# A change to a kernel

A Trainium2 kernel in Tile. Each change is traced through the code before it is run; then its result is given, and at the end why.

## The inputs

From the reference program:

~~~python
kernel_name = 'mk_gps_d2_gnn_r16_b4cb25'
~~~

The reference program's inputs, by name, type and shape:

~~~text
x: float32 [6250, 256]
src: int32 [106250]
dst: int32 [106250]
L0_gnn_W: float32 [256, 8, 32]
L0_gnn_att_src: float32 [8, 32]
L0_gnn_att_dst: float32 [8, 32]
L0_gnn_bias: float32 [256]
L0_mix_Wqkv: float32 [768, 256]
L0_mix_ln1_g: float32 [256]
L0_mix_ln1_b: float32 [256]
L0_mix_W1: float32 [256, 256]
L0_mix_b1: float32 [256]
L0_mix_W2: float32 [256, 256]
L0_mix_b2: float32 [256]
L0_mix_ln2_g: float32 [256]
L0_mix_ln2_b: float32 [256]
L0_ffn_router_w: float32 [8, 256]
L0_ffn_w1: float32 [8, 256, 256]
L0_ffn_b1: float32 [8, 256]
L0_ffn_w2: float32 [8, 256, 256]
L0_ffn_b2: float32 [8, 256]
L1_gnn_W1: float32 [4, 64, 256]
L1_gnn_a1: float32 [4, 128]
L1_gnn_W2: float32 [256, 256]
L1_gnn_a2: float32 [512]
L1_mix_W_qkv: float32 [256, 768]
L1_mix_b_qkv: float32 [768]
L1_mix_W_out: float32 [256, 256]
L1_mix_b_out: float32 [256]
L1_ffn_W1: float32 [256, 1024]
L1_ffn_b1: float32 [1024]
L1_ffn_Wg: float32 [1024, 8]
L1_ffn_bg: float32 [8]
L1_ffn_Wd: float32 [8, 1024, 256]
L1_ffn_bd: float32 [8, 256]
~~~

## The kernel

This version passes the check below. Parts that the changes do not touch are left out, as marked.

~~~python
import math
from contextlib import ExitStack
import concourse.bass as bass
import concourse.tile as tile
from concourse import mybir
from concourse._compat import with_exitstack
from concourse.masks import make_identity
F32 = mybir.dt.float32
F32R = mybir.dt.float32r
BF = mybir.dt.bfloat16
I32 = mybir.dt.int32
AF = mybir.ActivationFunctionType
ALU = mybir.AluOpType
AX = mybir.AxisListType
PSUM = bass.MemoryType.PSUM
DRAM = bass.MemoryType.DRAM
P = 128
N = 6250
D = 256
E = 106250
NB = 49
NP = NB * P
BL = N - (NB - 1) * P
NT = 18
NPC = 3
NH = NT // NPC
CAP = NT * P
TW = 264
MT = 7 * P
EC = 831
CH = [3] * 15 + [2] * 2
SC = [20, 16, 13]
SCM = max(SC)
CM = max(CH)
CW = CM * P
FM = 2
FW = FM * P
NEG = -1e30
PAD_DST = 1 << 20
AHEAD = 2
def ap_of(ap, offset, dims):
    return bass.AP(tensor=ap.tensor, offset=ap.offset + offset, ap=[list(d) for d in dims])
class Filler:
    def __init__(self):
        self.q = []
        self.first = []
        self.free = True
    def add(self, gen):
        self.q.append(gen)
    def add_first(self, gen):
        self.first.append(gen)
    def run(self, budget):
        while budget > 0 and (self.q or self.first):
            if self.first and self.free:
                for cost in self.first.pop(0):
                    budget -= abs(cost)
                continue
            try:
                cost = next(self.q[0])
                self.free = cost < 0
                budget -= abs(cost)
            except StopIteration:
                self.q.pop(0)
                self.free = True
    def drain(self):
        self.run(1e30)
@with_exitstack
def gps_kernel(ctx, tc, I, out, dbg=None):
    nc = tc.nc
    V, S_, G, TE, SP = nc.vector, nc.scalar, nc.gpsimd, nc.tensor, nc.sync
    dram = ctx.enter_context(tc.tile_pool(name="dram", bufs=1, space=DRAM))
    const = ctx.enter_context(tc.tile_pool(name="const", bufs=1))
    ps = ctx.enter_context(tc.tile_pool(name="ps", bufs=1, space=PSUM))
    def bank(tag):
        return ps.tile([P, 512], F32, tag=tag, bufs={"agg": 2, "sm": 2, "mm": 4}[tag], name=tag)
    ident = const.tile([P, P], F32, name="ident")
    make_identity(nc, ident)
    iota_row = const.tile([P, P], F32, name="iota_row")
    iota_col = const.tile([P, 1], F32, name="iota_col")
    ones = const.tile([P, P], F32, name="ones")
    V.memset(ones[:], 1.0)
    eps5 = const.tile([P, 1], F32, name="eps5")
    V.memset(eps5[:], 1e-5)
    tie = const.tile([P, 8], F32, name="tie")
    srcx = const.tile([P, NB, NT], I32, name="srcx")
    nov = const.tile([P, 1], I32, name="nov")
    keep = const.tile([P, NB], F32, name="keep")
    rel = const.tile([P, NB, NT], BF, name="rel")
    iota_bf = const.tile([P, P], BF, name="iota_bf")
    rfm = const.tile([P, NB, NT], BF, name="rfm")
    rbm = const.tile([P, NB, NT], BF, name="rbm")
    fm = const.tile([P, NB, NT], BF, name="fm")
    lm = const.tile([P, NB, NT], BF, name="lm")
    adp0 = const.tile([P, NB, 24], BF, name="adp0")
    adp1 = const.tile([P, NB, 12], BF, name="adp1")
    adp2 = const.tile([P, NB, 3], BF, name="adp2")
    mv0 = const.tile([P, NB, 2], F32, name="mv0")
    rs0 = const.tile([P, NB], F32, name="rs0")
    nm0 = const.tile([P, NB], F32, name="nm0")
    relT = dram.tile([NB, NT, P], BF, name="relT")
    rmask = dram.tile([2, NB, P], F32, name="rmask")
    dcopy = dram.tile([P, EC], I32, name="dcopy")
    table0 = dram.tile([2 * NP, TW], F32, name="table0")
    table1 = dram.tile([2 * NP, TW], F32, name="table1")
    meta = dram.tile([MT, 4], I32, name="meta")
    xmid = dram.tile([NP, D], F32, name="xmid")
    xmix = dram.tile([NP, D], F32, name="xmix")
    xn3 = [dram.tile([n * P, D], F32, name=f"xn3_{i}") for i, n in enumerate(SC)]
    xres = dram.tile([NP, D], F32, name="xres")
    ybuf = [dram.tile([(n + 7) * P, D], F32, name=f"ybuf_{i}") for i, n in enumerate(SC)]
    sp = ctx.enter_context(tc.tile_pool(name="sp", bufs=2))
    chunks = []
    for n in CH:
        chunks.append((sum(CH[:len(chunks)]), n))
    NC = len(CH)
# ... lines 116 to 123 left out
    def split(hi, lo, src):
        S_.activation(hi, src, AF.Copy)
        V.tensor_sub(lo, src, hi.bitcast(F32))
    def mm3(o, ah, al, bh, bl, start, stop):
        TE.matmul(o, ah, bh, start=start, stop=False)
        TE.matmul(o, ah, bl, start=False, stop=False)
        TE.matmul(o, al, bh, start=False, stop=stop)
    def stats(mv, x, n):
        st = sp.tile([P, CM, 6], F32, tag="bnst", bufs=2, name="bnst")
        for j in range(n):
            V.bn_stats(out=st[:, j, :], in_=x[:, j, :])
            V.bn_aggr(out=mv[:, j, :], in_=st[:, j, :])
    def rstd_of(r, nm, mv):
        S_.activation(r, mv[:, :, 1], AF.Sqrt, bias=eps5[:])
        V.reciprocal(r, r)
        V.scalar_tensor_tensor(nm, mv[:, :, 0], -1.0, r, op0=ALU.mult, op1=ALU.mult)
    def normed(o, x, r, nm, n):
        for j in range(n):
            S_.activation(o[:, j, :], x[:, j, :], AF.Identity, bias=nm[:, j:j + 1], scale=r[:, j:j + 1])
    def layernorm(o, x, n):
        mv = sp.tile([P, CM, 2], F32, tag="mv", bufs=2, name="mv")
        r = sp.tile([P, 2, CM], F32, tag="rstd", bufs=3, name="rstd")
        stats(mv, x, n)
        rstd_of(r[:, 0, :n], r[:, 1, :n], mv[:, :n])
        normed(o, x, r[:, 0], r[:, 1], n)
    def bcast_row(pool, name, src, width, q=None):
        t = pool.tile([P, width], F32, tag=name, name=name)
        (q or SP).dma_start(t[:], ap_of(src, 0, [[0, P], [1, width]]))
        return t
    def col_vec(pool, name, src, k):
        t = pool.tile([P, k], F32, tag=name, name=name)
        SP.dma_start(t[:], src.rearrange("(k p) -> p k", p=P))
        return t
    def kd(ap):
        return ap.rearrange("(k p) n -> p k n", p=P)
    def load_kd(pool, name, src, n, tag=None):
        t = pool.tile([P, 2, n], F32, tag=tag or name, name=name)
        SP.dma_start(t[:], kd(src))
        return t
    def split_w(pool, name, t, n):
        hi = pool.tile([P, 2, n], F32R, tag=name + "h", bufs=1, name=name + "h")
        lo = pool.tile([P, 2, n], F32R, tag=name + "l", bufs=1, name=name + "l")
        split(hi[:], lo[:], t)
        return hi, lo
    def fold(pool, dst, w, att, H):
        for k in range(2):
            pr = pool.tile([P, D], F32, tag="fold", name="fold")
            V.tensor_tensor(out=pr[:], in0=w[:, k, :D], in1=att[:], op=ALU.mult)
            V.tensor_reduce(out=dst[:, k, :], in_=pr[:].rearrange("p (h d) -> p h d", h=H), axis=AX.X, op=ALU.add)
    def transp(pool, name, xt, n, bufs=1, w=None):
        w = w or (CW if n > 1 else P)
        hi = pool.tile([P, 2, w], F32R, tag=name + "h", bufs=bufs, name=name + "h")
        lo = pool.tile([P, 2, w], F32R, tag=name + "l", bufs=bufs, name=name + "l")
        for k in range(2):
            pt_ = bank("mm")
            for j in range(n):
                TE.transpose(pt_[:, j * P:(j + 1) * P], xt[:, j, k * P:(k + 1) * P], ident[:])
            split(hi[:, k, :n * P], lo[:, k, :n * P], pt_[:, :n * P])
        return hi, lo
    def rows_of(ap, b0, n):
        return ap[b0 * P:(b0 + n) * P, :].rearrange("(j p) f -> p j f", p=P)
    def load_nodes(t, src, b0, n):
        if b0 + n == NB and src is I["x"]:
            V.memset(t[:, n - 1, :], 0.0)
            SP.dma_start(t[:BL, n - 1, :], src[(NB - 1) * P:N, :])
            n -= 1
        if n:
            SP.dma_start(t[:, :n], rows_of(src, b0, n))
    def bc(v, n):
        return v[:, None, :].to_broadcast([P, n, D])
    def top(c, pl, n, ntop):
        sh = [P, n, 8]
        def t_(tag, w=8):
            return sp.tile([P, CM, w], F32, tag=tag, bufs=2, name=tag)[:, :n, :]
# ... lines 198 to 231 left out
    def edge_ranges(pp):
        ir = pp.tile([P, P], I32, name="ir")
# ... lines 234 to 236 left out
        ic = pp.tile([P, 1], I32, name="ic")
# ... lines 238 to 240 left out
        d0 = pp.tile([P, 1], I32, name="d0")
        SP.dma_start(d0[:], ap_of(dst_p, 1, [[EC, P], [1, 1]]))
        SP.dma_start(dcopy[:], ap_of(dst_p, 1, [[EC, P], [1, EC]]))
        d0f = pp.tile([P, 1], F32, name="d0f")
        V.tensor_copy(d0f[:], d0[:])
        thr = pp.tile([P, P], F32, name="thr")
        V.tensor_scalar(thr[:], iota_row[:], float(P), None, op0=ALU.mult)
        lt = pp.tile([P, P], F32, name="lt")
        V.tensor_scalar(lt[:], thr[:], d0f[:, 0:1], None, op0=ALU.is_gt)
        pq = bank("sm")
        TE.matmul(pq[:P, 0:1], lt[:], ones[:, 0:1], start=True, stop=True)
        q = pp.tile([P, 1], F32, name="q")
        V.tensor_scalar(q[:], pq[:, 0:1], -1.0, 0.0, op0=ALU.add, op1=ALU.max)
        qi = pp.tile([P, 1], I32, name="qi")
        V.tensor_copy(qi[:], q[:])
        drow = pp.tile([P, EC], I32, name="drow")
        G.indirect_dma_start(out=drow[:], out_offset=None, in_=dcopy[:],
                             in_offset=bass.IndirectOffsetOnAxis(ap=qi[:, 0:1], axis=0))
        drf = pp.tile([P, EC], BF, name="drf")
        thc = pp.tile([P, 1], F32, name="thc")
        V.tensor_scalar(thc[:], iota_col[:], float(P), None, op0=ALU.mult)
        cnt = pp.tile([P, 1], F32, name="cnt")
        V.tensor_scalar(drf[:], drow[:], thc[:, 0:1], None, op0=ALU.is_lt)
        V.tensor_reduce(out=cnt[:], in_=drf[:], axis=AX.X, op=ALU.add)
        ptr = pp.tile([P, 1], F32, name="ptr")
        V.scalar_tensor_tensor(ptr[:], q[:], float(EC), cnt[:], op0=ALU.mult, op1=ALU.add)
        pt_ = bank("sm")
        TE.transpose(pt_[:1, :P], ptr[:, 0:1], ident[:])
        ptri = pp.tile([1, P], I32, name="ptri")
        V.tensor_copy(ptri[:], pt_[:1, :P])
        ptrf = pp.tile([1, P], F32, name="ptrf")
        V.tensor_copy(ptrf[:], pt_[:1, :P])
        pb = bank("sm")
        TE.matmul(pb[:, :P], ones[0:1, :], ptrf[:], start=True, stop=True)
        c = pp.tile([P, NB + 1], F32, name="c")
        V.tensor_copy(c[:], pb[:, :NB + 1])
        n_ = pp.tile([P, NB], F32, name="n_")
        V.tensor_sub(n_[:], c[:, 1:], c[:, :NB])
        V.tensor_scalar(keep[:], n_[:], float(CAP), None, op0=ALU.is_le)
        ni = pp.tile([P, NB], I32, name="ni")
# ... lines 281 to 283 left out
        k_ = pp.tile([P, NB], F32, name="k_")
        V.tensor_mul(k_[:], n_[:], keep[:])
        V.tensor_sub(n_[:], n_[:], k_[:])
        end = pp.tile([P, NB], F32, name="end")
# ... lines 288 to 290 left out
        mi = pp.tile([P, 7, 4], I32, name="mi")
        mt = pp.tile([P, 4], F32, name="mt")
        for k in range(7):
# ... lines 294 to 298 left out
            eq = pp.tile([P, 2, NB], F32, tag="eq", bufs=2, name="eq")
            for j, v in enumerate((n_[:], c[:, :NB])):
                V.scalar_tensor_tensor(eq[:, j, :], iota_row[:, :NB], mt[:, 2:3], v, op0=ALU.is_equal, op1=ALU.mult)
            se = pp.tile([P, 2], F32, tag="se", bufs=2, name="se")
# ... lines 303 to 308 left out
        zero = pp.tile([P, TW], F32, name="zero")
        V.memset(zero[:], 0.0)
        for t in (table0, table1):
            S_.dma_start(t[NP:].rearrange("(p j) w -> p j w", p=P), zero[:, None, :].to_broadcast([P, NB, TW]))
        return ptri
    def edge_loads(pp, ptri):
        dsth = pp.tile([P, NB, NT + 2], I32, name="dsth")
        srcr = pp.tile([P, NB, NT], I32, name="srcr")
        for b in range(NB):
            r = SP.value_load(ptri[0:1, b:b + 1], min_val=0, max_val=E)
            SP.dma_start(srcr[:, b, :], src_p[bass.ds(r, CAP)].rearrange("(p t) -> p t", t=NT))
            w = dst_p[bass.ds(r, CAP)]
            SP.dma_start(dsth[:, b, :], bass.AP(tensor=w.tensor, offset=w.offset, ap=[[NT, P], [1, NT + 2]]))
        return srcr, dsth
    GB = 7
    def edge_flags(pp, srcr, dsth, g):
        bs = slice(g * GB, (g + 1) * GB)
        kp = keep[:, bs, None]
        ov = pp.tile([P, GB], F32, tag="ov", bufs=2, name="ov")
        V.tensor_scalar(ov[:], keep[:, bs], -1.0, 1.0, op0=ALU.mult, op1=ALU.add)
        node = pp.tile([P, GB], F32, tag="node", bufs=2, name="node")
        V.tensor_scalar(node[:], iota_row[:, bs], float(P), iota_col[:, 0:1], op0=ALU.mult, op1=ALU.add)
        on = pp.tile([P, GB], F32, tag="on", bufs=2, name="on")
        V.tensor_mul(on[:], node[:], ov[:])
        V.tensor_tensor(out=srcx[:, bs, :], in0=srcr[:, bs, :], in1=kp.to_broadcast([P, GB, NT]), op=ALU.mult)
        x_ = pp.tile([P, GB], F32, tag="x_", bufs=2, name="x_")
        V.scalar_tensor_tensor(x_[:], ov[:], float(NP), on[:], op0=ALU.mult, op1=ALU.add)
        V.tensor_tensor(out=srcx[:, bs, 0], in0=srcx[:, bs, 0], in1=x_[:], op=ALU.add)
        df = pp.tile([P, GB, NT + 2], F32, tag="df", bufs=1, name="df")
# ... lines 338 to 344 left out
        base = pp.tile([P, GB], F32, tag="base", bufs=2, name="base")
        V.tensor_scalar(base[:], iota_row[:, bs], float(P), None, op0=ALU.mult)
        rf_ = pp.tile([P, GB, NT], F32, tag="rf_", bufs=1, name="rf_")
        V.tensor_sub(rf_[:], cur, base[:, :, None].to_broadcast([P, GB, NT]))
        V.tensor_copy(rel[:, bs, :], rf_[:])
        def flag(o, a, b2):
            V.tensor_tensor(out=o, in0=a, in1=b2, op=ALU.not_equal)
            V.tensor_scalar(o, o, NEG, None, op0=ALU.mult)
# ... lines 353 to 355 left out
        flag(rbm[:, bs, 0:NT - 1], cur[:, :, 0:NT - 1], cur[:, :, 1:NT])
        flag(fm[:, bs, :], cur, df[:, :, 0:1].to_broadcast([P, GB, NT]))
        flag(lm[:, bs, :], cur, df[:, :, NT + 1:NT + 2].to_broadcast([P, GB, NT]))
        rm = pp.tile([P, 2, GB], F32, tag="rm", bufs=2, name="rm")
        V.tensor_copy(rm[:, 0, :], fm[:, bs, NT - 1])
        V.tensor_copy(rm[:, 1, :], lm[:, bs, 0])
        pr = bank("sm")
        TE.transpose(pr[:2 * GB, :P], rm[:].rearrange("p a b -> p (a b)"), ident[:])
        rmT = pp.tile([2 * GB, P], F32, tag="rmT", bufs=2, name="rmT")
        S_.activation(rmT[:], pr[:2 * GB, :P], AF.Copy)
        for a in range(2):
            SP.dma_start(rmask[a, bs, :], rmT[a * GB:(a + 1) * GB, :])
        pr = bank("sm")
        TE.transpose(pr[:GB * NT, :P], rf_[:].rearrange("p a b -> p (a b)"), ident[:])
        rT = pp.tile([GB * NT, P], BF, tag="rT", bufs=2, name="rT")
        S_.activation(rT[:], pr[:GB * NT, :P], AF.Copy)
        SP.dma_start(relT[bs].rearrange("b t p -> (b t) p"), rT[:])
    vbuf = [const.tile([8, 2, P + 1], F32, name=f"vbuf{i}") for i in range(2)]
    for v in vbuf:
        V.memset(v[:, 0, 0:1], NEG)
        V.memset(v[:, 1, P:P + 1], NEG)
    nblk = [0]
    gp = None
    RB = 8
    def gat_gather(table, b):
        halves = []
        for h in range(NPC):
            rows = gp.tile([P, NH, TW], F32, tag="rows", bufs=RB, name="rows")
            for t in range(NH):
                G.indirect_dma_start(
                    out=rows[:, t, :], out_offset=None, in_=table[:],
                    in_offset=bass.IndirectOffsetOnAxis(ap=srcx[:, b, h * NH + t:h * NH + t + 1], axis=0))
            halves.append(rows)
        return halves
    def gat_pre(adp, b, H):
        stb = gp.tile([P, NT, P], BF, tag="stb", bufs=2, name="stb")
        SP.dma_start(stb[:], ap_of(relT[:], b * CAP, [[0, P], [P, NT], [1, P]]))
        V.tensor_scalar(stb[:], stb[:], iota_col[:, 0:1], None, op0=ALU.is_equal)
        rmt = gp.tile([8, 2, P], F32, tag="rmt", bufs=2, name="rmt")
        SP.dma_start(rmt[:H], ap_of(rmask[:], b * P, [[0, H], [NB * P, 2], [1, P]]))
        pad = bank("sm")
        for t in range(NT):
            TE.matmul(pad[:, t * 3 * H:(t + 1) * 3 * H], stb[:, t, :], adp[:, b, :3 * H], start=True, stop=True)
        ad = gp.tile([P, H, NT], F32, tag="adt", bufs=2, name="adt")
        V.tensor_reduce(out=ad, in_=pad[:, :NT * 3 * H].rearrange("p (t k h) -> p h t k", t=NT, k=3),
                        axis=AX.X, op=ALU.add)
        return ad, rmt
    def gat_scores(b, H, slope, rows, pre):
        ad, rmt = pre
        sh = [P, H, NT]
        e = gp.tile([P, H, NT], F32, tag="e", bufs=2, name="e")
        for h in range(NPC):
            hs = slice(h * NH, (h + 1) * NH)
            V.tensor_tensor(out=e[:, :, hs], in0=rows[h][:, :, D:D + H].rearrange("p t h -> p h t"),
                            in1=ad[:, :, hs], op=ALU.add)
        V.scalar_tensor_tensor(e, e, slope, e, op0=ALU.mult, op1=ALU.max)
        e2 = e[:].rearrange("p h t -> p (h t)")
        if H > 1:
            rf = gp.tile([P, H, NT], F32, tag="rf", bufs=2, name="rf")
            rb = gp.tile([P, H, NT], F32, tag="rb", bufs=2, name="rb")
            S_.activation(rf, rfm[:, b:b + 1, :].to_broadcast(sh), AF.Copy)
            S_.activation(rb, rbm[:, b:b + 1, :].to_broadcast(sh), AF.Copy)
            rf2 = rf.rearrange("p h t -> p (h t)")
            rb2 = rb.rearrange("p h t -> p (h t)")
        else:
            rf2, rb2 = rfm[:, b, :], rbm[:, b, :]
        f = gp.tile([P, H, NT], F32, tag="f", bufs=2, name="f")
        bk = gp.tile([P, H, NT], F32, tag="bk", bufs=2, name="bk")
        f2 = f.rearrange("p h t -> p (h t)")
        b2 = bk.rearrange("p h t -> p (h t)")
        V.tensor_tensor_scan(f2, rf2, e2, NEG, op0=ALU.add, op1=ALU.max)
        V.tensor_tensor_scan(b2[:, ::-1], rb2[:, ::-1], e2[:, ::-1], NEG, op0=ALU.add, op1=ALU.max)
        pc = bank("sm")
        TE.transpose(pc[:H, 0:P], f[:, :, NT - 1], ident[:])
        TE.transpose(pc[:H, P:2 * P], bk[:, :, 0], ident[:])
        vb = vbuf[nblk[0] % 2]
        nblk[0] += 1
        V.tensor_tensor_scan(vb[:H, 0, 1:P + 1], rmt[:H, 0, :], pc[:H, 0:P], NEG, op0=ALU.add, op1=ALU.max)
        V.tensor_tensor_scan(vb[:H, 1, 0:P][:, ::-1], rmt[:H, 1, ::-1], pc[:H, P:2 * P][:, ::-1], NEG,
                             op0=ALU.add, op1=ALU.max)
        TE.transpose(pc[:, 2 * P:2 * P + H], vb[:H, 0, 0:P], ident[:H, :H])
        TE.transpose(pc[:, 2 * P + H:2 * P + 2 * H], vb[:H, 1, 1:P + 1], ident[:H, :H])
        pb = pc[:, 2 * P:2 * P + 2 * H]
        V.tensor_tensor(out=f, in0=f, in1=bk, op=ALU.max)
        V.tensor_tensor(out=bk, in0=fm[:, b:b + 1, :].to_broadcast(sh),
                        in1=pb[:, 0:H, None].to_broadcast(sh), op=ALU.add)
        V.tensor_tensor(out=f, in0=f, in1=bk, op=ALU.max)
        V.tensor_tensor(out=bk, in0=lm[:, b:b + 1, :].to_broadcast(sh),
                        in1=pb[:, H:2 * H, None].to_broadcast(sh), op=ALU.add)
        V.tensor_tensor(out=f, in0=f, in1=bk, op=ALU.max)
        V.tensor_sub(e, e, f)
        return e
    def gat_block(b, H, slope, rows, pre):
        e = gat_scores(b, H, slope, rows, pre)
        pa = bank("agg")
        w = D + H if H > 1 else 258
        if H == 1:
            pe = gp.tile([P, NT], F32, tag="pe", bufs=2, name="pe")
            S_.activation(pe[:], e.rearrange("p h t -> p (h t)"), AF.Exp)
        for h in range(NPC):
            hs = slice(h * NH, (h + 1) * NH)
            s = gp.tile([P, NH, P], F32, tag="s", bufs=3, name="s")
            V.tensor_tensor(out=s[:], in0=iota_bf[:, None, :].to_broadcast([P, NH, P]),
                            in1=rel[:, b, hs, None].to_broadcast([P, NH, P]), op=ALU.is_equal)
            r = rows[h]
            if H > 1:
                S_.activation(r[:, :, D:D + H].rearrange("p t h -> p h t"), e[:, :, hs], AF.Exp)
                r4 = r[:, :, :D].rearrange("p t (h d) -> p t h d", h=H)
                V.tensor_tensor(out=r4, in0=r4,
                                in1=r[:, :, D:D + H, None].to_broadcast([P, NH, H, D // H]), op=ALU.mult)
            else:
                for t in range(NH):
                    S_.activation(s[:, t, :], s[:, t, :], AF.Copy, scale=pe[:, h * NH + t:h * NH + t + 1])
            for t in range(NH):
                TE.matmul(pa[:, :w], s[:, t, :], r[:, t, :w], start=(h == 0 and t == 0),
                          stop=(h == NPC - 1 and t == NH - 1))
        return pa
    def put_ad(adp, b, pst, c0, H):
        t = sp.tile([P, 8], F32, tag="adr", bufs=2, name="adr")[:, :H]
        V.tensor_copy(adp[:, b, 0:H], pst[:, c0:c0 + H])
        V.tensor_sub(t, pst[:, c0:c0 + H], adp[:, b, 0:H])
        V.tensor_copy(adp[:, b, H:2 * H], t)
        V.tensor_sub(t, t, adp[:, b, H:2 * H])
        V.tensor_copy(adp[:, b, 2 * H:3 * H], t)
    def overfull(table, adp, H, slope, den):
        with tc.tile_pool(name="ov", bufs=1) as op:
            def t_(tag, w, dt=F32):
                return op.tile([P, w], dt, tag=tag, name=tag)
# ... lines 484 to 487 left out
            with tc.For_i(0, n, 1) as i:
# ... lines 489 to 502 left out
                V.tensor_tensor(out=rl[:], in0=di[:], in1=mi[:, 1:2], op=ALU.subtract)
                s, sT, sb, sm = t_("os", P), t_("osT", P), t_("osb", P, BF), t_("osm", P)
                V.tensor_scalar(s[:], iota_row[:], rl[:, 0:1], None, op0=ALU.is_equal)
                pt_ = bank("sm")
                TE.transpose(pt_[:, :P], s[:], ident[:])
                V.tensor_copy(sT[:], pt_[:, :P])
                V.tensor_copy(sb[:], pt_[:, :P])
                V.tensor_scalar(sm[:], pt_[:, :P], -1.0, -NEG, op0=ALU.add, op1=ALU.mult)
                pad = bank("sm")
                TE.matmul(pad[:, :3 * H], sb[:], adp[:].rearrange("p b k -> p (b k)")[:, bass.ds(rb * (3 * H), 3 * H)],
                          start=True, stop=True)
                e, tm = t_("oe", H), t_("otm", H)
                V.tensor_reduce(out=e[:], in_=pad[:, :3 * H].rearrange("p (k h) -> p h k", k=3), axis=AX.X, op=ALU.add)
                V.tensor_add(e[:], e[:], row[:, D:D + H])
                V.scalar_tensor_tensor(e[:], e[:], slope, e[:], op0=ALU.mult, op1=ALU.max)
                for h in range(H):
                    dg, em = t_("odg", P), t_("oem", P)
                    V.tensor_scalar(dg[:], ident[:], e[:, h:h + 1], None, op0=ALU.mult)
                    pe = bank("mm")
                    TE.matmul(pe[:, :P], ones[:], dg[:], start=True, stop=True)
                    V.tensor_add(em[:], pe[:, :P], sm[:])
                    V.tensor_reduce(out=tm[:, h:h + 1], in_=em[:], axis=AX.X, op=ALU.max)
                mo, cb = t_("omo", H), t_("ocb", 1)
# ... lines 526 to 529 left out
                S_.activation(mo[:], mo[:], AF.Exp)
                pm = bank("sm")
                TE.matmul(pm[:, :H], sT[:], mx[:], start=True, stop=True)
                V.tensor_sub(e[:], e[:], pm[:, :H])
# ... lines 534 to 536 left out
                def heads(v):
                    return v[:, :D].rearrange("p (h d) -> p h d", h=H)
                def bc_(v):
                    return v.rearrange("p (h o) -> p h o", o=1).to_broadcast([P, H, D // H])
                V.tensor_tensor(out=heads(msg), in0=heads(row), in1=bc_(msg[:, D:]), op=ALU.mult)
                pa = bank("agg")
                TE.matmul(pa[:, :D + H], s[:], msg[:], start=True, stop=True)
                V.tensor_tensor(out=heads(acc), in0=heads(acc), in1=bc_(mo[:]), op=ALU.mult)
# ... lines 545 to 553 left out
    def den0(o, a):
        V.tensor_scalar(o, a, 1e-16, None, op0=ALU.add)
    def den1(o, a):
        V.tensor_scalar(o, a, 1e-30, None, op0=ALU.max)
    def attention(table, adp, H, slope, done, filler, budget):
        rows = {b: gat_gather(table, b) for b in range(AHEAD)}
        pre = {0: gat_pre(adp, 0, H)}
        for b in range(NB):
            if b + AHEAD < NB:
                rows[b + AHEAD] = gat_gather(table, b + AHEAD)
            if b + 1 < NB:
                pre[b + 1] = gat_pre(adp, b + 1, H)
            done(b, gat_block(b, H, slope, rows.pop(b), pre.pop(b)))
            filler.run(budget(b))
    fl = Filler()
    pro_cm = tc.tile_pool(name="pro", bufs=1)
    pro = pro_cm.__enter__()
    pp_cm = tc.tile_pool(name="prep", bufs=1)
    pp = pp_cm.__enter__()
    xs = pro.tile([P, NB, D], F32, bufs=1, name="xs")
# ... lines 574 to 576 left out
    wt = pro.tile([P, 2, 272], F32, tag="wld", bufs=1, name="wt")
# ... lines 578 to 581 left out
    kvh = pro.tile([P, 2, 512], F32R, name="kvh")
    kvl = pro.tile([P, 2, 512], F32R, name="kvl")
    for i in range(2):
        cs = slice(i * D, (i + 1) * D)
        wt = pro.tile([P, 2, 272], F32, tag="wld", bufs=1, name="wkv")
# ... lines 587 to 593 left out
    ves = [pro.tile([P, 2, 130], F32, tag=f"ve{i}", bufs=1, name=f"ve{i}") for i in range(2)]
    for v in ves:
        V.memset(v[:, :, P:P + 1], 1.0)
    pkv = [bank("agg") for _ in range(2)]
    for ci in range(NC):
        b0, n = chunks[ci]
        normed(xs[:, b0:b0 + n], xs[:, b0:b0 + n], rs0[:, b0:b0 + n], nm0[:, b0:b0 + n], n)
        xh, xl = transp(pro, "pxt", xs[:, b0:b0 + n], n, 2)
        for j in range(n):
            b = b0 + j
            js = slice(j * P, (j + 1) * P)
            kr = BL if b == NB - 1 else P
            ph = bank("mm")
            for k in range(2):
                mm3(ph[:, :272], xh[:, k, js], xl[:, k, js], w0h[:, k, :], w0l[:, k, :], k == 0, k == 1)
            ht = pro.tile([P, 264], F32, tag="ht", bufs=2, name="ht")
            S_.activation(ht[:], ph[:, :264], AF.Copy)
            put_ad(adp0, b, ph, 264, 8)
            SP.dma_start(table0[b * P:(b + 1) * P, :], ht[:])
            pk = bank("mm")
            for k in range(2):
                mm3(pk[:, :512], xh[:, k, js], xl[:, k, js], kvh[:, k, :], kvl[:, k, :], k == 0, k == 1)
            ex = pro.tile([P, D], F32, tag="ex", bufs=2, name="ex")
            S_.activation(ex[:], pk[:, :D], AF.Exp)
            ke = pro.tile([P, D], F32, tag="ke", bufs=2, name="ke")
# ... lines 619 to 627 left out
    kvbd = const.tile([P, 2, 132], F32, name="kvbd")
# ... lines 629 to 637 left out
    with tc.tile_pool(name="w0", bufs=1, reuse_waits="tile") as wp, \
            tc.tile_pool(name="g0", bufs=1, reuse_waits="tile") as gp:
        tw_cm = tc.tile_pool(name="tw0", bufs=2, reuse_waits="tile")
# ... lines 641 to 648 left out
        g2 = bcast_row(wp, "g2", I["L0_mix_ln2_g"], D)
# ... lines 650 to 652 left out
        w1h = wp.tile([P, 8, 2, D], F32R, name="w1h")
        w1l = wp.tile([P, 8, 2, D], F32R, name="w1l")
        w2e = wp.tile([P, 8, 2, D], F32, name="w2e")
# ... lines 656 to 659 left out
        b1e = wp.tile([P, 8, 2], F32, name="b1e")
        SP.dma_start(b1e[:], I["L0_ffn_b1"].rearrange("e (k p) -> p e k", p=P))
        b2e = wp.tile([8, D], F32, name="b2e")
        SP.dma_start(b2e[:], I["L0_ffn_b2"])
        wt = tw.tile([P, 2, 272], F32, tag="wld1", bufs=1, name="wt1")
# ... lines 665 to 669 left out
        dp_cm = tc.tile_pool(name="d0", bufs=1, reuse_waits="tile")
        dp = dp_cm.__enter__()
        accs = {}
        def mix0(ci):
            b0, n = chunks[ci]
            nt = n * P
            x = dp.tile([P, CM, D], F32, tag="cx", bufs=3, name="cx")
            accs[ci] = x
            load_nodes(x, I["x"], b0, n)
            xn = dp.tile([P, CM, D], F32, tag="cxn", name="cxn")
# ... lines 680 to 682 left out
            qt = dp.tile([P, 2, CW], F32, tag="qt", name="qt")
            for m in range(2):
                pq_ = bank("mm")
                for k in range(2):
                    mm3(pq_[:, :nt], qh[:, k, m * P:(m + 1) * P], ql[:, k, m * P:(m + 1) * P],
                        xh[:, k, :nt], xl[:, k, :nt], k == 0, k == 1)
                ex = dp.tile([P, CW], F32, tag="he", bufs=2, name="exq")
# ... lines 690 to 693 left out
            u = dp.tile([P, CM, D], F32, tag="u", name="u")
            for j in range(n):
                pt_ = bank("mm")
                for c in range(2):
                    TE.matmul(pt_[:, c * 132:(c + 1) * 132], qt[:, c, j * P:(j + 1) * P], kvbd[:, c, :],
                              start=True, stop=True)
                pv = pt_[:, :264].rearrange("p (c n) -> p c n", c=2)
                z = sp.tile([P, 2, 4], F32, tag="z", bufs=2, name="z")
                V.tensor_scalar(z[:], pv[:, :, P:P + 4], 1e-6, None, op0=ALU.add)
# ... lines 703 to 713 left out
            hm = dp.tile([P, 2, CW], F32, tag="qt", name="hm")
            for m in range(2):
                ph_ = bank("mm")
                for k in range(2):
                    mm3(ph_[:, :nt], m1h[:, k, m * P:(m + 1) * P], m1l[:, k, m * P:(m + 1) * P],
# ... lines 719 to 722 left out
            for j in range(n):
                py = bank("mm")
                for k in range(2):
                    TE.matmul(py[:, :D], hm[:, k, j * P:(j + 1) * P], m2[:, k, :], start=(k == 0), stop=(k == 1))
# ... lines 727 to 733 left out
        def gat0_done(b, pa):
# ... lines 735 to 737 left out
            rd = sp.tile([P, 8], F32, tag="rd", bufs=2, name="rd")
            V.tensor_scalar(rd[:], pa[:, D:D + 8], 1e-16, None, op0=ALU.add)
            V.reciprocal(rd[:], rd[:])
            t = dp.tile([P, D], F32, tag="gt", bufs=2, name="gt")
# ... lines 742 to 750 left out
        def moe(ci):
# ... lines 752 to 754 left out
            xn = dp.tile([P, CM, D], F32, tag="cxn", name="cxn2")
# ... lines 756 to 758 left out
            yield .25 * n
            pl = bank("sm")
            for j in range(n):
                i = 0
# ... lines 763 to 767 left out
            cmb = sp.tile([P, CM, 8], F32, tag="cmb", bufs=2, name="cmb")
            top(cmb[:, :n], pl[:, :n * 8].rearrange("p (j e) -> p j e", e=8), n, 2)
            yield .9 * n
            pcT = bank("sm")
            for j in range(n):
                TE.transpose(pcT[:8, j * P:(j + 1) * P], cmb[:, j, :], ident[:])
            cT = sp.tile([8, CW], F32, tag="cT", bufs=1, name="cT")
            S_.activation(cT[:, :nt], pcT[:8, :nt], AF.Copy)
            for j in range(n):
                pb_ = bank("mm")
                TE.matmul(pb_[:, :D], cT[:, j * P:(j + 1) * P], b2e[:], start=True, stop=True)
                V.tensor_add(acc[:, j, :], acc[:, j, :], pb_[:, :D])
                yield .5
            for e in range(8):
                h = dp.tile([P, 2, CW], F32, tag="he", bufs=2, name="he")
                for m in range(2):
                    ph_ = bank("mm")
                    for k in range(2):
                        ms = slice(m * P, (m + 1) * P)
# ... lines 787 to 790 left out
                for j in range(n):
                    py = bank("mm")
                    for k in range(2):
                        TE.matmul(py[:, :D], h[:, k, j * P:(j + 1) * P], w2e[:, e, k, :],
# ... lines 795 to 802 left out
            xn = dp.tile([P, CM, D], F32, tag="cxn", name="cxn3")
# ... lines 804 to 806 left out
            for j in range(n):
                ph = bank("mm")
                for k in range(2):
                    js = slice(j * P, (j + 1) * P)
                    mm3(ph[:, :264], xh[:, k, js], xl[:, k, js], z1h[:, k, :], z1l[:, k, :], k == 0, k == 1)
                ht = dp.tile([P, TW], F32, tag="ht", bufs=2, name="ht1")
# ... lines 813 to 823 left out
    with tc.tile_pool(name="w1", bufs=1, reuse_waits="tile") as wp, \
            tc.tile_pool(name="g1", bufs=1, reuse_waits="tile") as gp:
        tw_cm = tc.tile_pool(name="tw1", bufs=2, reuse_waits="tile")
        tw = tw_cm.__enter__()
        wt = tw.tile([P, 2, 272], F32, tag="wld", bufs=1, name="wt2")
# ... lines 829 to 832 left out
        wq = tw.tile([P, 2, 3 * D], F32, bufs=1, name="wq1")
        SP.dma_start(wq[:], kd(I["L1_mix_W_qkv"]))
        wo = load_kd(wp, "wo", I["L1_mix_W_out"], D)
        mean = tw.tile([P, 4], F32, bufs=1, name="mean")
# ... lines 837 to 846 left out
        mb = tw.tile([P, 2], F32, bufs=1, name="mb")
# ... lines 848 to 857 left out
        wvT = tw.tile([P, 2, D], F32, bufs=1, name="wvT")
        for k in range(2):
            pt_ = bank("mm")
            for c in range(2):
                TE.transpose(pt_[:, c * P:(c + 1) * P], wq[:, c, 2 * D + k * P:2 * D + (k + 1) * P], ident[:])
            S_.activation(wvT[:, k, :], pt_[:, :D], AF.Copy)
        wvo = tw.tile([P, 2, D], F32, bufs=1, name="wvo")
        for m in range(2):
            po = bank("mm")
            for k in range(2):
                TE.matmul(po[:, :D], wvT[:, k, m * P:(m + 1) * P], wo[:, k, :], start=(k == 0), stop=(k == 1))
            S_.activation(wvo[:, m, :], po[:, :D], AF.Copy)
        voh, vol = split_w(wp, "vo", wvo[:], D)
        bo = bcast_row(wp, "bo1", I["L1_mix_b_out"], D)
        po = bank("mm")
        for k in range(2):
            TE.matmul(po[:, :D], bv_c[:, k:k + 1].to_broadcast([P, P]), wo[:, k, :], start=(k == 0), stop=(k == 1))
        V.tensor_add(bo[:], bo[:], po[:, :D])
        tw_cm.__exit__(None, None, None)
        dp_cm = tc.tile_pool(name="d1", bufs=2, reuse_waits="tile")
        dp = dp_cm.__enter__()
        csq = wp.tile([P, 2], F32, name="csq")
        V.memset(csq[:], 0.0)
        kvs = wp.tile([P, 2, 258], F32, name="kvs")
        kvo = wp.tile([P, 2, 257], F32, name="kvo")
        def xnorm1(ci):
            b0, n = chunks[ci]
            x = dp.tile([P, CM, D], F32, tag="cx", bufs=2, name="cx1")
            SP.dma_start(x[:, :n], rows_of(xmid, b0, n))
            xn = dp.tile([P, CM, D], F32, tag="cxn", bufs=1, name="cxn1")
            normed(xn, x, rs0[:, b0:b0 + n], nm0[:, b0:b0 + n], n)
            return x, transp(dp, "xt", xn, n)
        def kv1():
            pkv = [bank("mm") for _ in range(2)]
            for ci in range(NC):
                b0, n = chunks[ci]
# ... lines 894 to 897 left out
                for j in range(n):
                    kr = BL if b0 + j == NB - 1 else P
                    js = slice(j * P, (j + 1) * P)
                    pk = bank("mm")
                    for k in range(2):
                        mm3(pk[:, :512], xh[:, k, js], xl[:, k, js], kv1h[:, k, :], kv1l[:, k, :], k == 0, k == 1)
                    kc = dp.tile([P, D], F32, tag="kc", bufs=2, name="kc")
                    V.tensor_add(kc[:], pk[:, :D], bk[:])
                    k2 = dp.tile([P, D], F32, tag="k2", bufs=2, name="k2")
                    f = sp.tile([P, 2], F32, tag="f1", bufs=2 * CM, name="f1")
# ... lines 908 to 911 left out
                    ve = dp.tile([P, 258], F32, tag="ve1", bufs=2, name="ve1")
                    S_.activation(ve[:, :D], pk[:, D:], AF.Copy, scale=f[:, 0:1])
                    V.tensor_copy(ve[:, D:D + 1], f[:, 0:1])
                    k2s = dp.tile([P, D], F32, tag="k2s", bufs=2 * CM, name="k2s")
# ... lines 916 to 921 left out
                    yield 2.2
                pcs = bank("sm")
                for c in range(2):
                    for j in range(n):
# ... lines 926 to 938 left out
            kvT = dp.tile([P, 2, D], F32, tag="kvT", bufs=1, name="kvT")
            for k in range(2):
                pt_ = bank("mm")
                for c in range(2):
                    TE.transpose(pt_[:, c * P:(c + 1) * P], kvs[:, c, k * P:(k + 1) * P], ident[:])
                S_.activation(kvT[:, k, :], pt_[:, :D], AF.Copy)
            V.memset(kvo[:, :, D:D + 1], 1.0)
            for m in range(2):
                po = bank("mm")
                for k in range(2):
                    TE.matmul(po[:, :D], kvT[:, k, m * P:(m + 1) * P], wo[:, k, :], start=(k == 0), stop=(k == 1))
                S_.activation(kvo[:, m, :D], po[:, :D], AF.Copy)
            yield 4.
        def mix1(ci):
# ... lines 953 to 956 left out
            q2 = dp.tile([P, 2, CW], F32, tag="q2", bufs=1, name="q2")
            qq = dp.tile([P, 2, CW], F32, tag="qq", bufs=1, name="qq")
            for m in range(2):
                pq_ = bank("mm")
                ms = slice(m * P, (m + 1) * P)
                for k in range(2):
# ... lines 963 to 965 left out
                yield .33 * n
            pn = bank("sm")
            for j in range(n):
                for m in range(2):
                    TE.matmul(pn[:, j:j + 1], qq[:, m, j * P:(j + 1) * P], ones[:, 0:1], start=(m == 0), stop=(m == 1))
            nrm = sp.tile([P, CM], F32, tag="nrm", bufs=2, name="nrm")
# ... lines 972 to 974 left out
            for j in range(n):
                js = slice(j * P, (j + 1) * P)
                pt_ = bank("mm")
                for k in range(2):
                    TE.matmul(pt_[:, :257], q2[:, k, js], kvo[:, k, :], start=(k == 0), stop=(k == 1))
                f = sp.tile([P, 2], F32, tag="f2", bufs=2, name="f2")
                V.tensor_scalar(f[:, 0:1], pt_[:, D:D + 1], 1e-7, None, op0=ALU.add)
                V.reciprocal(f[:, 0:1], f[:, 0:1])
                V.tensor_scalar(f[:, 1:2], f[:, 0:1], nrm[:, j:j + 1], 1e-12, op0=ALU.mult, op1=ALU.max)
                V.reciprocal(f[:, 1:2], f[:, 1:2])
                V.tensor_mul(f[:, 1:2], f[:, 1:2], f[:, 0:1])
                V.scalar_tensor_tensor(x[:, j, :], pt_[:, :D], f[:, 1:2], x[:, j, :], op0=ALU.mult, op1=ALU.add)
                po_ = bank("mm")
                for k in range(2):
                    mm3(po_[:, :D], xh[:, k, js], xl[:, k, js], voh[:, k, :], vol[:, k, :], k == 0, k == 1)
# ... lines 990 to 992 left out
        def gat1_done(b, pa):
            rd = sp.tile([P, 8], F32, tag="rd", bufs=2, name="rd1")
            V.tensor_scalar(rd[:, :4], pa[:, D:D + 4], 1e-30, None, op0=ALU.max)
            V.reciprocal(rd[:, :4], rd[:, :4])
            t = dp.tile([P, 1, D], F32, tag="gt", bufs=2, name="gt1")
# ... lines 998 to 1000 left out
            ex = dp.tile([P, 1, D], F32, tag="gx", bufs=2, name="gx1")
# ... lines 1002 to 1004 left out
            xh, xl = transp(dp, "zt", t, 1, 2)
            pz = bank("mm")
            for k in range(2):
                mm3(pz[:, :258], xh[:, k, :], xl[:, k, :], z2h[:, k, :], z2l[:, k, :], k == 0, k == 1)
            zt = dp.tile([P, TW], F32, tag="zrow", bufs=2, name="zrow")
# ... lines 1010 to 1019 left out
    RB = 7
    overfull(table0, adp2, 1, 0.01, den1)
    with tc.tile_pool(name="w2", bufs=1, reuse_waits="tile") as wp, \
            tc.tile_pool(name="g2", bufs=1, reuse_waits="tile") as gp:
        dp_cm = tc.tile_pool(name="d2", bufs=1, reuse_waits="tile")
        dp = dp_cm.__enter__()
        f1h = wp.tile([P, 2, 1024], F32R, name="f1h")
        f1l = wp.tile([P, 2, 1024], F32R, name="f1l")
        for q_ in range(4):
            t = dp.tile([P, 2, D], F32, tag="hf", name="fwl")
# ... lines 1030 to 1032 left out
        wg = wp.tile([P, 8, 8], F32, name="wg")
        SP.dma_start(wg[:], kd(I["L1_ffn_Wg"]))
        bg = bcast_row(wp, "bg", I["L1_ffn_bg"], 8)
        bd = wp.tile([8, D], F32, name="bd")
        SP.dma_start(bd[:], I["L1_ffn_bd"])
        wd = wp.tile([P, 8, 8, D], F32, name="wd")
# ... lines 1039 to 1041 left out
        tri = wp.tile([P, P], BF, name="tri")
        V.tensor_scalar(tri[:], iota_row[:], iota_col[:, 0:1], None, op0=ALU.is_gt)
        onesb = wp.tile([P, P], BF, name="onesb")
        V.memset(onesb[:], 1.0)
        ntile = wp.tile([P, 32], F32, name="ntile")
        V.tensor_copy(ntile[:], iota_row[:, :32])
        nsh = wp.tile([P, 8, SCM], F32, name="nsh")
        V.memset(nsh[:], 1.0)
        V.memset(nsh[:, :, 0:1], 0.0)
        pw = wp.tile([P, NB], F32, name="pw")
        accs = {}
        masks = {}
        def acc2(ci):
            b0, n = chunks2[ci]
            accs[ci] = dp.tile([P, FM, D], F32, tag="cx", bufs=3, name="cx2")
            SP.dma_start(accs[ci][:, :n], rows_of(xmix, b0, n))
        def sc_of(b):
            return next(i for i in range(len(SC)) if sc0[i] <= b < sc0[i] + SC[i])
        def gat2_done(b, pa):
            ci = next(i for i in range(len(chunks2)) if chunks2[i][0] <= b < chunks2[i][0] + chunks2[i][1])
# ... lines 1062 to 1065 left out
            rd = sp.tile([P, 8], F32, tag="rd", bufs=2, name="rd2")
# ... lines 1067 to 1074 left out
        def hidden(h, xh, xl, nt):
            for m in range(8):
                ph_ = bank("mm")
                ms = slice(m * P, (m + 1) * P)
                for k in range(2):
                    mm3(ph_[:, :nt], f1h[:, k, ms], f1l[:, k, ms], xh[:, k, :nt], xl[:, k, :nt], k == 0, k == 1)
                S_.activation(h[:, m, :nt], ph_[:, :nt], AF.Gelu, bias=fb1[:, m:m + 1])
                yield .33 * nt / P
        def gate(ci):
# ... lines 1084 to 1086 left out
            xn = dp.tile([P, FM, D], F32, tag="cxn", bufs=1, name="cxnf")
            layernorm(xn, acc, n)
            s = sc_of(b0)
            SP.dma_start(rows_of(xn3[s], b0 - sc0[s], n), xn[:, :n])
            xh, xl = transp(dp, "xt", xn, n, 1, FW)
            yield .25 * n
            h = dp.tile([P, 8, FW], F32, tag="hf", name="hf")
            yield from hidden(h, xh, xl, nt)
            pl = bank("sm")
            for j in range(n):
                for k in range(8):
                    TE.matmul(pl[:, j * 8:(j + 1) * 8], h[:, k, j * P:(j + 1) * P], wg[:, k, :],
                              start=(k == 0), stop=(k == 7))
            lg = sp.tile([P, FM, 8], F32, tag="lgt", bufs=2, name="lgt")
            V.tensor_tensor(out=lg[:, :n], in0=pl[:, :n * 8].rearrange("p (j e) -> p j e", e=8),
                            in1=bg[:, None, :].to_broadcast([P, n, 8]), op=ALU.add)
            cmb = sp.tile([P, FM, 8], F32, tag="cmb", bufs=2, name="cmbf")
            top(cmb[:, :n], lg[:, :n], n, 1)
            V.tensor_reduce(out=pw[:, b0:b0 + n], in_=cmb[:, :n], axis=AX.X, op=ALU.add)
            s = sc_of(b0)
            if b0 == sc0[s]:
                masks[s] = dp.tile([P, SCM, 8], BF, tag="mk", bufs=2, name="mk")
            V.tensor_scalar(masks[s][:, b0 - sc0[s]:b0 - sc0[s] + n, :], cmb[:, :n], 0.0, None, op0=ALU.is_gt)
            pcT = bank("sm")
            for j in range(n):
                TE.transpose(pcT[:8, j * P:(j + 1) * P], cmb[:, j, :], ident[:])
            cT = sp.tile([8, FW], F32, tag="cT", bufs=1, name="cTf")
            S_.activation(cT[:, :nt], pcT[:8, :nt], AF.Copy)
            yield 2.0 * n
            for j in range(n):
                pb_ = bank("mm")
                TE.matmul(pb_[:, :D], cT[:, j * P:(j + 1) * P], bd[:], start=True, stop=True)
                V.tensor_add(acc[:, j, :], acc[:, j, :], pb_[:, :D])
            SP.dma_start(rows_of(xres, b0, n), acc[:, :n])
            yield .5 * n
        def experts(s):
            nb, bb = SC[s], sc0[s]
            T = nb + 7
            mk = masks.pop(s)
            mf = mk[:, :nb, :].rearrange("p b e -> p (b e)")
            pw_ = bank("sm")
            TE.matmul(pw_[:, :nb * 8], tri[:], mf, start=True, stop=True)
            pt_ = bank("sm")
            TE.matmul(pt_[:, :nb * 8], onesb[:], mf, start=True, stop=True)
            def t_(tag, shape, dt=F32, bufs=1):
                return dp.tile(shape, dt, tag=tag, bufs=bufs, name=tag)
            tot = t_("rt_tot", [P, 8, SCM])
            V.tensor_copy(tot[:, :, :nb], pt_[:, :nb * 8].rearrange("p (b e) -> p e b", e=8))
            if nb < SCM:
                V.memset(tot[:, :, nb:], 0.0)
            inc = t_("rt_inc", [P, 8, SCM])
            V.tensor_tensor_scan(inc[:].rearrange("p e b -> p (e b)"), nsh[:].rearrange("p e b -> p (e b)"),
                                 tot[:].rearrange("p e b -> p (e b)"), 0.0, op0=ALU.mult, op1=ALU.add)
            cti = t_("rt_cti", [P, 8], I32)
            V.tensor_scalar(cti[:], inc[:, :, SCM - 1], 127.0, None, op0=ALU.add)
            V.tensor_scalar(cti[:], cti[:], 7, None, op0=ALU.arith_shift_right)
            ct = t_("rt_ct", [P, 8])
            V.tensor_copy(ct[:], cti[:])
            end = t_("rt_end", [P, 8])
            V.tensor_tensor_scan(end[:], ones[:, :8], ct[:], 0.0, op0=ALU.mult, op1=ALU.add)
            st = t_("rt_st", [P, 8])
            V.tensor_sub(st[:], end[:], ct[:])
            V.tensor_scalar(st[:], st[:], float(P), None, op0=ALU.mult)
            V.tensor_sub(inc[:], inc[:], tot[:])
            V.tensor_tensor(out=inc[:], in0=inc[:], in1=st[:, :, None].to_broadcast([P, 8, SCM]), op=ALU.add)
            V.tensor_tensor(out=inc[:, :, :nb], in0=inc[:, :, :nb],
                            in1=pw_[:, :nb * 8].rearrange("p (b e) -> p e b", e=8), op=ALU.add)
            V.tensor_tensor(out=inc[:, :, :nb], in0=inc[:, :, :nb],
                            in1=mk[:, :nb, :].rearrange("p b e -> p e b"), op=ALU.mult)
            slot = t_("rt_slot", [P, SCM])
            V.tensor_reduce(out=slot[:, :nb], in_=inc[:, :, :nb].rearrange("p e b -> p b e"), axis=AX.X, op=ALU.add)
            sli = t_("rt_sli", [P, SCM], I32, 2)
            V.tensor_copy(sli[:, :nb], slot[:, :nb])
            ki = t_("rt_ki", [P, SCM], I32)
            V.tensor_scalar(ki[:, :nb], sli[:, :nb], 7, None, op0=ALU.arith_shift_right)
            kf = t_("rt_kf", [P, SCM])
            V.tensor_copy(kf[:, :nb], ki[:, :nb])
            pf = t_("rt_pf", [P, SCM])
            V.scalar_tensor_tensor(pf[:, :nb], kf[:, :nb], -float(P), slot[:, :nb], op0=ALU.mult, op1=ALU.add)
            te = t_("rt_te", [P, 32, 7])
            V.tensor_tensor(out=te[:, :T], in0=ntile[:, :T, None].to_broadcast([P, T, 7]),
                            in1=end[:, None, :7].to_broadcast([P, T, 7]), op=ALU.is_ge)
            tf = t_("rt_tf", [P, 32])
# ... lines 1170 to 1172 left out
            yield 3.0
            pp_ = bank("sm")
            for j in range(nb):
                oh = t_("rt_oh", [P, P], F32, 2)
# ... lines 1177 to 1186 left out
            def fetch(g):
                n = min(FM, T - g)
                xgs[g] = dp.tile([P, FM, D], F32, tag="xg", bufs=2, name="xg")
                for i in range(n):
                    G.indirect_dma_start(out=xgs[g][:, i, :], out_offset=None, in_=xn3[s][:],
                                         in_offset=bass.IndirectOffsetOnAxis(ap=node[:, g + i:g + i + 1], axis=0))
            fetch(0)
            yield 3.
            for g in range(0, T, FM):
# ... lines 1196 to 1200 left out
                h = dp.tile([P, 8, FW], F32, tag="hf", name="hx")
                yield from hidden(h, xh, xl, n * P)
                for i in range(n):
                    r = TE.value_load(ti[0:1, g + i:g + i + 1], min_val=0, max_val=7 * 8 * D)
                    py = bank("mm")
                    for k in range(8):
                        TE.matmul(py[:, :D], h[:, k, i * P:(i + 1) * P], wdf[:, bass.ds(r + k * D, D)],
                                  start=(k == 0), stop=(k == 7))
                    yt = dp.tile([P, D], F32, tag="yt", bufs=2, name="yt")
# ... lines 1210 to 1212 left out
            for j in range(nb):
                b = bb + j
                yg = dp.tile([P, D], F32, tag="yg", bufs=2, name="yg")
                G.indirect_dma_start(out=yg[:], out_offset=None, in_=ybuf[s][:],
                                     in_offset=bass.IndirectOffsetOnAxis(ap=sli[:, j:j + 1], axis=0))
                xr = dp.tile([P, D], F32, tag="xr", bufs=2, name="xr")
# ... lines 1219 to 1227 left out
def layout(a):
    import numpy as np
    c = np.ascontiguousarray
    pad = 4096
    o = {k: a[k] for k in (
        "x", "L0_gnn_bias", "L0_mix_b1", "L0_mix_b2", "L0_mix_ln1_g", "L0_mix_ln1_b", "L0_mix_ln2_g", "L0_mix_ln2_b",
        "L0_ffn_w1", "L0_ffn_w2", "L0_ffn_b1", "L0_ffn_b2", "L1_gnn_a2", "L1_mix_W_qkv", "L1_mix_b_qkv",
        "L1_mix_W_out", "L1_mix_b_out", "L1_ffn_W1", "L1_ffn_b1", "L1_ffn_Wg", "L1_ffn_bg", "L1_ffn_Wd", "L1_ffn_bd")}
    src, dst = a["src"], a["dst"]
    o["src"] = np.concatenate([src, np.zeros(pad, src.dtype)])
    o["dst"] = np.concatenate([np.full(1, -1, dst.dtype), dst, np.full(pad, PAD_DST, dst.dtype)])
    o["L0_gnn_W"] = a["L0_gnn_W"].reshape(D, D)
    o["L0_gnn_att_src"] = a["L0_gnn_att_src"].reshape(D)
# ... lines 1241 to 1249 left out
    o["L1_gnn_W2T"] = a["L1_gnn_W2"].T
    return {k: c(v) for k, v in o.items()}
def kernel(**inputs):
    import numpy as np
# ... lines 1254 to 1257 left out
    for name, a in layout({k: np.asarray(v) for k, v in inputs.items()}).items():
        arrays[f"in_{name}_dram"] = a
        args[name] = nc.dram_tensor(f"in_{name}_dram", a.shape, mybir.dt.from_np(a.dtype), kind="ExternalInput").ap()
    out = nc.dram_tensor("out_0_dram", (N, D), F32, kind="ExternalOutput").ap()
    with tile.TileContext(nc, schedule_with_timeline_sim=True) as tc:
        gps_kernel(tc, args, {"out": out})
    r = run_bass_kernel_spmd(nc, [arrays], core_ids=[0])
    return r.results[0]["out_0_dram"]
~~~

## The check

Each version is built for the chip and then run in the instruction-level simulator with its race detector on. The run must end, and the outputs must be finite and agree with the reference within bounds. A version can fail by a data race, a semaphore race, a deadlock, NaN or inf, wrong values, a read of memory that it has not written, or a refusal by the build. The simulator fills memory that was never written with NaN and refuses most reads of bytes that still belong to an earlier tile. Tile gives a tile its slot at its first write; tiles of one tag take their slots in the order in which the code first writes them, while other ready work may be reordered; a deadlock over slots is found when the kernel is built. The race detector takes semaphore waits and drains, with what follows from them, as order. Queue order serves between TensorE's matmuls and transposes, except in the row-tile case below; on another engine it does not order a compute instruction's write after an earlier compute instruction's read, whatever the distance. It also counts as data races, when nothing orders them, two engines on one PSUM bank and 32-partition quadrant, reads included; two matmuls from different row tiles of one tiling mode into one bank and quadrant; and two Pool instructions in which different Q7 cores both read or both write the same 16 partitions, the cores being counted from each operand's start partition. A wait on an engine's compute instruction covers its earlier compute instructions. Most reads of SBUF or PSUM bytes last written under another tensor's name are refused, padding included.

## Change 1, to the kernel above

~~~diff
--- before.py
+++ after.py
@@ -72,7 +72,7 @@
     const = ctx.enter_context(tc.tile_pool(name="const", bufs=1))
     ps = ctx.enter_context(tc.tile_pool(name="ps", bufs=1, space=PSUM))
     def bank(tag):
-        return ps.tile([P, 512], F32, tag=tag, bufs={"agg": 2, "sm": 2, "mm": 4}[tag], name=tag)
+        return ps.tile([P, 512], F32, tag=tag, bufs={"agg": 2, "at": 2, "sm": 1, "mm": 3}[tag], name=tag)
     ident = const.tile([P, P], F32, name="ident")
     make_identity(nc, ident)
     iota_row = const.tile([P, P], F32, name="iota_row")
@@ -393,7 +393,7 @@
         V.tensor_scalar(stb[:], stb[:], iota_col[:, 0:1], None, op0=ALU.is_equal)
         rmt = gp.tile([8, 2, P], F32, tag="rmt", bufs=2, name="rmt")
         SP.dma_start(rmt[:H], ap_of(rmask[:], b * P, [[0, H], [NB * P, 2], [1, P]]))
-        pad = bank("sm")
+        pad = bank("at")
         for t in range(NT):
             TE.matmul(pad[:, t * 3 * H:(t + 1) * 3 * H], stb[:, t, :], adp[:, b, :3 * H], start=True, stop=True)
         ad = gp.tile([P, H, NT], F32, tag="adt", bufs=2, name="adt")
@@ -425,7 +425,7 @@
         b2 = bk.rearrange("p h t -> p (h t)")
         V.tensor_tensor_scan(f2, rf2, e2, NEG, op0=ALU.add, op1=ALU.max)
         V.tensor_tensor_scan(b2[:, ::-1], rb2[:, ::-1], e2[:, ::-1], NEG, op0=ALU.add, op1=ALU.max)
-        pc = bank("sm")
+        pc = bank("at")
         TE.transpose(pc[:H, 0:P], f[:, :, NT - 1], ident[:])
         TE.transpose(pc[:H, P:2 * P], bk[:, :, 0], ident[:])
         vb = vbuf[nblk[0] % 2]
~~~

### Trace

1. Hunks in order.
   - `bank`: the bufs map goes from agg 2, sm 2, mm 4 to agg 2, at 2, sm 1, mm 3. All tiles are [P, 512] F32, one 2 KiB bank each.
   - `gat_pre`: `pad` moves from tag "sm" to tag "at".
   - `gat_scores`: `pc` moves from tag "sm" to tag "at".

2. Does PSUM still hold the tags? Before: 2+2+4 = 8 banks. After: 2+2+1+3 = 8. The Trainium skill gives 8 banks of 2 KiB per partition, so the space fits. The key "at" is in the map, so neither call raises a KeyError.

3. Can the "at" tag cycle on itself? The order in `attention` is `gat_pre(0)` with pad0, then for b=0 pad1, then pc0; for b=1 pad2, pc1; and so on to b=48, where only pc48 is taken.
   - With two slots, pad0 and pad1 hold them. pc0 takes pad0's slot, freed by the `V.tensor_reduce(out=ad, ...)` of block 0.
   - pad2 takes pad1's slot. Its release needs only the reduce of block 1 into `adt`, bufs 2, where ad0 holds the other slot. ad0 is read by block 0's `e` add, which comes before pc0 and does not need pad2.
   - pc1 takes pc0's slot, freed by the last `pb` read in block 0's `lm` add. That needs only pc0 and earlier tiles.
   - In the middle, pad25 and pc24 follow the same pattern. No loop forms.
   - Widths: pad is 18·24 = 432 columns for H=8, and pc reaches 256+16 = 272. Both are within 512.

4. With "mm" at 3, does any code hold too many? `kv1` makes `pkv = [bank("mm") for _ in range(2)]`, which apparently stays live over the chunk loop. That leaves one slot for `pt_` in `transp` and for `pk`. Each `pt_` is emptied by `split`. The printed readers of `pk` are the `kc` add and the `ve` activation, neither of which needs a later mm tile in the printed lines. The accumulation into `pkv` is left out (916 to 921), so it is not judged further. `transp`, `hidden`, `mix0` and `mix1` take mm tiles one at a time, as far as printed.

5. With "sm" at 1, each place that takes two "sm" tiles needs the first to be finished without the second.
   - `edge_ranges`: `pq` is read into `q`, then `pt_` into `ptri` and `ptrf`, then `pb` into `c`. Strictly sequential.
   - `edge_flags`: the first `pr` is copied to `rmT` before the second `pr`, which goes to `rT`.
   - `overfull`: `pt_` is read into `sT`, `sb` and `sm` before `pad` is written. `pad` goes to `e`, and `pm` comes later. The printed lines are sequential.
   - `moe`: `pl` is consumed by `top`, whose body is partly left out, and `pcT` depends on that result, not the reverse.
   - `gate`: `pl` goes to `lg`, then `pcT` goes to `cT`. Sequential.

6. `experts` remains. The lines are `pw_ = bank("sm")`, `TE.matmul(pw_[:, :nb * 8], tri[:], mf, ...)`, `pt_ = bank("sm")`, `TE.matmul(pt_[:, :nb * 8], onesb[:], mf, ...)`. For s=0, nb = 20 and each writes 160 columns. Is `pw_` read before `pt_` is needed?
   - The next read is `V.tensor_copy(tot[:, :, :nb], pt_[...])`, on the second tile.
   - `inc` is then scanned from `tot`, `cti`, `ct`, `end` and `st` follow from `inc`, and `V.tensor_sub(inc[:], inc[:], tot[:])` runs.
   - Only after these comes `in1=pw_[:, :nb * 8].rearrange(...)`, added into `inc`. That is the reader of `pw_`, and its `in0` is `inc`.

7. Following the slot by hand: `pw_` takes the single sm slot at its matmul. `pt_`'s matmul is a first write and needs that slot, so it waits for the release of `pw_`. The release depends on every accessor of `pw_`, including the add into `inc`. That add needs `inc`, `inc` needs `tot`, and `tot` needs `pt_` written. The cycle is closed: pt_ matmul → pw_ release → inc add → tot copy → pt_ matmul.

8. Could reordering escape it? First writes within a tag keep code order, so `pw_` precedes `pt_`. Had the order swapped, `pt_` could have been freed by the `tot` copy, but the rule excludes it. The add cannot move ahead of the scan, because both use `inc`. No other sm slot exists, and the two "at" banks belong to another tag. The same shape recurs for s=1 (nb 16) and s=2 (nb 13).

9. Weighing: the "at" rotation is sound, the mm cut shows no printed cycle, and the sm cut closes a certain cycle in `experts` on every schedule. Slot deadlocks are found when the kernel is built, before any simulated value. The forecast is a deadlock over the "sm" slot between `pw_` and `pt_`.

Verdict before the run: it deadlocks (chance of passing: 3 in 100).

### Result

The version deadlocked.

~~~text
DeadlockException: Deadlock detected!
Tile rt_nid_36872 (needed by I-36873, InstTensorScalarPtr from kernel.py::1179) is waiting for a slot of tag 'rt_nid' (without tag= or offset=, a tile's tag is its name) of pool 'd2' (bufs=2); all of that tag's slots are held by rt_nid_36858, rt_nid_36865.
Tile xr_41921 (needed by I-41922, InstDMACopy from kernel.py::1219) is waiting for a slot of tag 'xr' (without tag= or offset=, a tile's tag is its name) of pool 'd2' (bufs=2); all of that tag's slots are held by xr_41905, xr_41913.
Tile sm_36819 (needed by I-36820, InstMatmult from kernel.py::1130) is waiting for a slot of tag 'sm' (without tag= or offset=, a tile's tag is its name) of pool 'ps' (bufs=1); all of that tag's slots are held by sm_36817.
Tile cx2_38564 (needed by I-38565, InstDMACopy from kernel.py::1057) is waiting for a slot of tag 'cx' of pool 'd2' (bufs=3); all of that tag's slots are held by cx2_36515, cx2_37111, cx2_37860.
Tile cxnf_38272 (needed by I-38283, InstActivation from kernel.py::142) is waiting for a slot of tag 'cxn' of pool 'd2' (bufs=1); all of that tag's slots are held by cxnf_37567.
Tile s_40288 (needed by I-40289, InstTensorTensor from kernel.py::458) is waiting for a slot of tag 's' (without tag= or offset=, a tile's tag is its name) of pool 'g2' (bufs=3); all of that tag's slots are held by s_39930, s_39944, s_39958.
Tile agg_39927 (needed by I-39938, InstMatmult from kernel.py::470) is waiting for a slot of tag 'agg' (without tag= or offset=, a tile's tag is its name) of pool 'ps' (bufs=2); all of that tag's slots are held by agg_39223, agg_39581.
Tile rmt_40944 (needed by I-40945, InstDMACopy from kernel.py::395) is waiting for a slot of tag 'rmt' (without tag= or offset=, a tile's tag is its name) of pool 'g2' (bufs=2); all of that tag's slots are held by rmt_40240, rmt_40586.
[cut]
~~~

## Trying a fix

Steps 6 and 7 hold: `sm_36819`, wanted by the InstMatmult of line 1130, is `pt_`, and `sm_36817`, holding the only "sm" slot, is `pw_`. The cut message's other printed lines are likely knock-on waits. The repair tried here frees the first tile without the second.

~~~diff
--- before.py
+++ after.py
@@ -1125,6 +1125,4 @@
             mk = masks.pop(s)
             mf = mk[:, :nb, :].rearrange("p b e -> p (b e)")
-            pw_ = bank("sm")
-            TE.matmul(pw_[:, :nb * 8], tri[:], mf, start=True, stop=True)
             pt_ = bank("sm")
             TE.matmul(pt_[:, :nb * 8], onesb[:], mf, start=True, stop=True)
@@ -1133,4 +1131,6 @@
             tot = t_("rt_tot", [P, 8, SCM])
             V.tensor_copy(tot[:, :, :nb], pt_[:, :nb * 8].rearrange("p (b e) -> p e b", e=8))
+            pw_ = bank("sm")
+            TE.matmul(pw_[:, :nb * 8], tri[:], mf, start=True, stop=True)
             if nb < SCM:
                 V.memset(tot[:, :, nb:], 0.0)
~~~

Now `pt_` is written first and freed by the `tot` copy. `pw_` then takes the slot, and its reader, the add into `inc`, needs no later "sm" tile. PSUM stays at 2 + 2 + 1 + 3 = 8 banks, and both matmuls keep their operands. The residual risk is a second overlap in left-out lines, above all around `pp_` in `experts`, or with three "mm" banks. No printed line shows one, so a pass is likely. Chance of passing: 88 in 100.

The patched version passed the check.

The run confirms that freeing `pt_` before `pw_` is taken clears the deadlock, and no second overlap showed with one "sm" and three "mm" banks; the patched version was not run on a chip. The patch cures the fault and keeps all of the change. It gives up having both tiles alive at once: the matmul into `pw_` now waits for the `tot` copy. The forecast's doubt about `pp_` is settled by the pass.

## Why change 1 failed

A tile takes its slot at its first write, in code order within a tag, and the slot returns only after the tile's last reader. With one buffer, a tile whose last reader depends on the next tile of the same tag can never give up its slot. Before the change "sm" had two slots, which let `pw_` and `pt_` live at once.

On a chip. The build stops while the instructions are being ordered, so no program exists and nothing reaches a chip.

The trace in hindsight. Steps 6 and 7 decided the case and hold: two tiles alive together, and a loop through the slot. Step 8's point that reordering offers no escape holds under the stated rule.

Steps 4 and 5 rested partly on left-out lines: the accumulation into `pkv` and the body of `top`. The patched version keeps "at" at 2, "mm" at 3 and "sm" at 1 and passes, so those doubts and the "at" rotation of step 3 are settled for this check.

To carry over. When a change cuts the buffers of a tag, look in every user of that tag for more tiles alive together than buffers are left, and check whether any use of an earlier tile depends, directly or through other tiles, on the first write of the tile that must wait for its slot.
